# A change to a kernel

A Trainium2 kernel in raw Bass. Each change is traced through the code before it is run; then its result is given, and at the end why.

## The inputs

From the reference program:

~~~python
kernel_name = 'mk_cond_resid_d2_seqx_r2_135c8f'
~~~

The reference program's inputs, by name, type and shape:

~~~text
x: float32 [64, 128, 2048]
itok_B_0_15: int32 [64]
itok_B_78_3631: int32 [64]
L0_cond_weights: float32 [16, 128, 128]
L1_cond_log_dt: float32 [128]
L1_cond_C: float32 [128, 64, 2]
L1_cond_log_A_real: float32 [128, 64]
L1_cond_A_imag: float32 [128, 64]
L1_cond_D: float32 [128]
~~~

## The kernel

This version passes the check below. Parts that the changes do not touch are left out, as marked.

~~~python
import math
from contextlib import ExitStack
from itertools import accumulate
from typing import NamedTuple
import concourse.bass as bass
from concourse import mybir
F32 = mybir.dt.float32
F16 = mybir.dt.float16
I32 = mybir.dt.int32
U8 = mybir.dt.uint8
ALU = mybir.AluOpType
ACT = mybir.ActivationFunctionType
P = 128
NB, H, T = 64, 128, 2048
NC = 16
NM = 64
Q = 256
NJ = T // Q
HT = H // 2
NS = 9
US = 8.0
KS = 256.0
ROUND = 1.5 * 2.0 ** 23
TWO_PI_HI = 6.28125
TWO_PI_LO = 2 * math.pi - TWO_PI_HI
LN2_HI = 0.693359375
LN2_LO = math.log(2.0) - LN2_HI
KROW = 3 * P
MUL, ADD, SUB = ALU.mult, ALU.add, ALU.subtract
HALF = T // 2
UNIT = 512
TAPS = 29
PIECES = 5
RUNUP = 20
LENGTHS = 8
WAVES = 5
WIDE = 12
H1 = 4 * WIDE
NBW = NB // 2
FIRST = 35
XS, WS, STAGES = 6, 6, 8
MIXED = [3, 3, 3, 3, 2, 3, 3, 3, 2, 3]
LATER = len(MIXED)
QUARTERS = {2: (1, 1, 1, 1, 1, 1, 1, 1), 3: (2, 1, 2, 1, 2, 1, 2, 1)}
GS, LS = 8, 4
class Slot(NamedTuple):
    wide: bool
    first: int
    part: int
    made: bool
SLOTS = [Slot(True, 4 * i, 0, True) for i in range(WIDE)]
for i in range(H // 2 - 2 * WIDE):
    SLOTS.append(Slot(False, H1 + 2 * i, 0, True))
    if i % 3 == 2 and i // 3 < WIDE:
        SLOTS.append(Slot(True, 4 * (i // 3), 1, False))
NSL = len(SLOTS)
TABS, PAIR_OF, SLOT_OF = [], [], []
for s, sl in enumerate(SLOTS):
    TABS.append([])
    for k in range(2 if sl.wide else 1):
        TABS[s].append(len(PAIR_OF))
        PAIR_OF.append(sl.first // 2 + k)
        SLOT_OF.append(s)
MADE_NO = list(accumulate([0] + [int(SLOTS[s].made) for s in SLOT_OF]))
GT_AT = [t % 2 if t < 2 * WIDE else t % 4 for t in range(len(PAIR_OF))]
TOEP_AT = [t % 4 if s < LATER + 1 else (t - 2 * LATER - 2 + 4) % 8 for t, s in enumerate(SLOT_OF)]
ROW_AT = [s % 3 if s < WIDE else (s + 3) % 4 for s in range(NSL)]
ST_NO = [sum(SLOTS[r].wide == SLOTS[s].wide for r in range(s)) for s in range(NSL)]
X_AT = [n % XS if n < NBW else n % (XS // 2) for n in range(NB)]
STAGE_AT = [m % STAGES if m < 2 * NBW else m % (STAGES // 2) for m in range(2 * NB)]
MIX_AT = [[[] for _ in range(8)] for _ in range(NSL + 2)]
for c, number in enumerate(MIXED):
    n0 = FIRST + 1 + sum(MIXED[:c])
    quarters = [(n, k) for n in range(n0, n0 + number) for k in range(4)]
    for k in range(8):
        for _ in range(QUARTERS[number][k]):
            MIX_AT[c][k].append(quarters.pop(0))
def before(places, i):
    last = [j for j in range(i) if places[j] == places[i]]
    return last[-1] if last else None
def uses(places, i):
    return places[:i].count(places[i])
def u_bank(s, q):
    return 4 + (q % 2 if s <= LATER else q)
def u_bank_before(s, q):
    for r, p in ((r, p) for r in range(s, -1, -1) for p in range(3, -1, -1)):
        if (r, p) < (s, q) and u_bank(r, p) == u_bank(s, q):
            return r, p
    return None
def ap(t, offset, dims, parts=P, first=0):
    width = 1
    for n in t.shape[1:]:
        width *= n
    return bass.AP(t, offset + first * width, [[width, parts]] + [list(d) for d in dims])
def build(nc, x, cond, length, w_in, log_dt, c_in, log_a, a_im, d_in, out):
    u_wide = nc.dram_tensor("u_wide", [H1, 2, P, UNIT], F32, kind="Internal")
    u_full = nc.dram_tensor("u_full", [H - H1, P, HALF], F32, kind="Internal")
    k_dram = nc.dram_tensor("k_scratch", [H, 2, KROW], F16, kind="Internal")
    g_dram = nc.dram_tensor("g_scratch", [H1 // 2, P, 4 * Q], F16, kind="Internal")
    ctx = ExitStack()
    with ctx:
        def sb(name, shape, dt, where=ctx):
            return where.enter_context(nc.sbuf_tensor(name, shape, dt))
        def sem(name):
            return ctx.enter_context(nc.semaphore(name))
        cond_sb = sb("cond_sb", [1, NB], I32)
        len_i = sb("len_i", [P, 3], I32)
        len_f = sb("len_f", [P, 4], F32)
        row_i = sb("row_i", [P, 1], I32)
        row_p = sb("row_p", [P, 1], I32)
        row_f = sb("row_f", [P, 1], F32)
        pad = sb("pad", [P, 8], F32)
        d_col = sb("d_col", [P, 1], F32)
        act_in = sb("act_in", [P, 1], F32)
        ident = sb("ident", [P, P], F32)
        eyes = sb("eyes", [P, 2, NM], F16)
        lam_v = sb("lam_v", [P, H, 2, 2], F16)
        mask = sb("mask", [P, 4 * Q], U8)
        mask_w = sb("mask_w", [P, 2, UNIT], U8)
        a_re, a_imt = (sb(f"alpha_{n}", [P, H, 16], F32) for n in ("re", "im"))
        b_re, b_imt = (sb(f"beta_{n}", [P, H, 16], F32) for n in ("re", "im"))
        mixing = ExitStack()
        w_f = sb("w_f", [P, NC, H], F32, mixing)
        w_buf = [sb(f"w_buf{i}", [P, H], F32, mixing) for i in range(WS)]
        x_f = [sb(f"x_f{i}", [P, T], F32, mixing) for i in range(XS // 2)]
        mixing.close()
        later = ExitStack()
        st_full = [sb(f"st_full{i}", [P, 4 * UNIT], F16, later) for i in range(2)]
        sb("w_pad", [P, WS * H], F32, later)
        u_row3 = [sb("u_row3", [P, T], F32, later)]
        toep_later = [sb(f"toep{i}", [P, 2, 2, Q], F16, later) for i in range(4, 8)]
        gt_later = [sb(f"gt_sb{i}", [P, 2, 2, 2, P], F16, later) for i in range(2, 4)]
        later.close()
        sb("mixing_bytes", [P, (NC + WS) * H + XS // 2 * T], F32)
        stage = [sb(f"stage{i}", [P, HALF], F32) for i in range(STAGES // 2)]
        early = ExitStack()
        mask_i = sb("mask_i", [P, Q], I32, early)
        sb("early_pad", [P, T - Q], F32, early)
        stage += [sb(f"stage{i}", [P, HALF], F32, early) for i in range(STAGES // 2, STAGES)]
        x_f += [sb(f"x_f{i}", [P, T], F32, early) for i in range(XS // 2, XS)]
        early.close()
        u_row = [sb(f"u_row{i}", [P, T], F32) for i in range(3)] + u_row3
        u_t = [sb(f"u_t{i}", [P, 4, 2, UNIT], F16) for i in range(3)]
        making = ExitStack()
        waves = sb("waves", [P, 2 * NS + 1, H], F32, making)
        turns = waves[:, NS:2 * NS, :]
        wide = [sb(f"wide{i}", [P, NS, H], F32, making) for i in range(4)]
        turns_r = wide[3]
        ex = [sb(f"ex{i}", [P, 2, H], F32, making) for i in range(3)]
        ex_i = sb("ex_i", [P, 2, H], I32, making)
        nat = [sb(f"nat{i}", [P, 2 * P], F32, making) for i in range(3)]
        logs = sb("logs", [P, 2, H], F32, making)
        exps = sb("exps", [P, 2, H], F32, making)
        pw_re, pw_im = (sb(f"pw_{n}", [P, NS, H], F32, making) for n in ("re", "im"))
        making.close()
        tables = ExitStack()
        st_wide = [sb(f"st_wide{i}", [P, 4 * UNIT], F16, tables) for i in range(2)]
        g_x = [sb(f"g_x{i}", [P, 2, Q], F32, tables) for i in range(2)]
        g_y = sb("g_y", [P, 2, Q], F32, tables)
        g_sb = [sb(f"g_sb{i}", [P, 2, 2, Q], F16, tables) for i in range(GS)]
        gt_sb = [sb(f"gt_sb{i}", [P, 2, 2, 2, P], F16, tables) for i in range(2)] + gt_later
        lam_sb = [sb(f"lam_sb{i}", [P, 2, 2, 2, NM], F16, tables) for i in range(LS)]
        toep = [sb(f"toep{i}", [P, 2, 2, Q], F16, tables) for i in range(4)] + toep_later
        tables.close()
        sb("tables_bytes", [P, 11776], F32)
        shaping = ExitStack()
        k_lhs = sb("k_lhs", [P, H, 16], F32, shaping)
        tmp_t = sb("tmp_t", [P, 256], F32, shaping)
        p2 = sb("p2", [P, NS], F32, shaping)
        quarter_turn = sb("quarter_turn", [P, 1], F32, shaping)
        ai, cr, ci, dec, e_re, omega, cycles, freq = (
            sb(n, [P, H], F32, shaping) for n in ("ai", "cr", "ci", "dec", "e_re", "omega", "cycles", "freq"))
        s_re, s_im, k_a, k_b, c_top = (sb(n, [P, H], F32, shaping) for n in ("s_re", "s_im", "k_a", "k_b", "c_top"))
        k_zero = sb("k_zero", [P, 1], F32, shaping)
        k_head = sb("k_head", [P, 2, P], F16, shaping)
        k_body = [sb(f"k_body{k}", [16, 2, HT, 16], F16, shaping) for k in range(2)]
        shaping.close()
        outs = ExitStack()
        x_t = [sb(f"x_t{i}", [P, 4, UNIT], F16, outs) for i in range(2)]
        o_sb = [sb(f"o_sb{i}", [P, 2, UNIT], F32, outs) for i in range(4)]
        outs.close()
        sb("shaping_bytes", [P, H * 16 + 256 + NS + 1 + 13 * H + 1 + P + 2 * HT * 16], F32)
        bank = ctx.enter_context(nc.psum_tensor("bank", [P, 8, 512], F32))
        s_in = [sem(f"s_in{i}") for i in range(5)]
        s_const, s_tr, s_dve, s_pool = (sem(n) for n in ("s_const", "s_tr", "s_dve", "s_pool"))
        s_turn, s_wave, s_abs = (sem(n) for n in ("s_turn", "s_wave", "s_abs"))
        s_tab, s_msk, s_zero, s_masks = (sem(n) for n in ("s_tab", "s_msk", "s_zero", "s_masks"))
        s_km, s_kh, s_kl, s_kd = (sem(n) for n in ("s_km", "s_kh", "s_kl", "s_kd"))
        s_x = [sem(f"s_x{i}") for i in range(XS)]
        s_w = sem("s_w")
        s_mm, s_mq, s_ev, s_evd = (sem(n) for n in ("s_mm", "s_mq", "s_ev", "s_evd"))
        s_us = [sem(f"s_us{i}") for i in range(STAGES)]
        s_row = [[sem(f"s_row{i}_{h}") for h in range(4)] for i in range(4)]
        s_store = [sem(f"s_store{i}") for i in range(4)]
        s_t = [sem(f"s_t{i}") for i in range(8)]
        s_ut, s_uh, s_ul = (sem(n) for n in ("s_ut", "s_uh", "s_ul"))
        s_gx, s_gs, s_gh, s_g, s_go, s_lam, s_lamd = (
            sem(n) for n in ("s_gx", "s_gs", "s_gh", "s_g", "s_go", "s_lam", "s_lamd"))
        s_gt = [sem(f"s_gt{i}") for i in range(4)]
        s_gst = [sem(f"s_gst{i}") for i in range(GS)]
        s_gl = [sem(f"s_gl{i}") for i in range(GS)]
        s_st, s_sth, s_stl = (sem(n) for n in ("s_st", "s_sth", "s_stl"))
        s_xt, s_tz = sem("s_xt"), sem("s_tz")
        s_out, s_y, s_ov = (sem(n) for n in ("s_out", "s_y", "s_ov"))
        block = ctx.enter_context(nc.Block())
        class Chain:
            def __init__(self, eng, s):
                self.eng, self.s, self.n = eng, s, 0
            def __call__(self, ins):
                ins.then_inc(self.s, 1)
                self.n += 1
                self.eng.wait_ge(self.s, self.n)
        def slots(body):
            for c in range(NSL + 2):
                body(c)
        def has(c):
            return 0 <= c < NSL
        def wait(eng, s, value):
            if value > 0:
                eng.wait_ge(s, value)
        def batch_mixed(eng, n):
            if n < FIRST:
                eng.wait_ge(s_mm, n + 1)
            else:
                eng.wait_ge(s_mq, 4 * (n - FIRST + 1))
        def stage_free(eng, m):
            wait(eng, s_us[STAGE_AT[m]], 32 * uses(STAGE_AT, m))
        def stages_landed(eng, buffers, batches):
            for b in buffers:
                eng.wait_ge(s_us[b], 32 * STAGE_AT[:2 * batches].count(b))
        def mixing_over(eng):
            eng.wait_ge(s_mq, 4 * (NB - FIRST))
        def width(s):
            return NBW if SLOTS[s].wide else NB
        def groups(s):
            return 2 if SLOTS[s].wide else 4
        def channels(s):
            return 4 if SLOTS[s].wide else 2
        def at(s, j):
            g = groups(s)
            return (j % g * (NJ // g) + j // g) * width(s)
        def state_tile(s):
            return (st_wide if SLOTS[s].wide else st_full)[ST_NO[s] % 2]
        def st_at(s, h, part):
            w = NJ * width(s)
            return (2 * h + part) * w
        def state(s, part, j):
            w = NJ * width(s)
            return ap(state_tile(s), part * w + at(s, j), [[2 * w, channels(s)], [1, width(s)]])
        def new_state(s, j):
            return ap(bank, at(s, j - 1), [[NJ * width(s), channels(s)], [1, width(s)]])
        def u_at(s, h, tb, part, g):
            if SLOTS[s].wide:
                return 2 * UNIT * h + UNIT * part + 2 * P * tb + P * g
            return 2 * UNIT * (2 * h + tb) + UNIT * part + P * g
        def x_at(s, h, tb, g):
            if SLOTS[s].wide:
                return UNIT * h + 2 * P * tb + P * g
            return UNIT * (2 * h + tb) + P * g
        def tab(s, h):
            return TABS[s][h // 2], h % 2
        def lam_by_dve(s):
            return s < WIDE
        def backward(half):
            return half.rearrange("p (b t) -> p b t", t=P)[:, :, ::-1]
        def backward_to(half):
            return half.rearrange("p (b t) -> p b t", t=P)
        def loads_of_g(t):
            return sum(not SLOTS[SLOT_OF[r]].made for r in range(t % GS, t + 1, GS))
        def quarter_place(n, k):
            return stage[STAGE_AT[2 * n + k // 2]][:, UNIT * (k % 2):UNIT * (k % 2 + 1)]
        def store_last(eng, j, v):
            eng.wait_ge(s_ov, 4 * NSL - 1 + v)
            dst = bass.AP(out.tensor, (H - 1) * T + j * HALF + v * UNIT, [[H * T, NB], [1, UNIT]])
            eng.dma_start(dst, o_sb[3][j * NB:(j + 1) * NB, v, :]).then_inc(s_store[3], 16)
        @block.sync
        def _(sp):
            sp.dma_start(cond_sb[:, :], cond.rearrange("(a b) -> a b", a=1)).then_inc(s_in[3], 16)
            sp.dma_start(w_f[:, :, :], w_in.rearrange("s c d -> c s d")).then_inc(s_in[2], 16)
            def load_x(n):
                last = before(X_AT, n)
                if last is not None:
                    batch_mixed(sp, last)
                sp.dma_start(x_f[X_AT[n]][:, :], x[n, :, :]).then_inc(s_x[X_AT[n]], 16)
            def store_half(n, j):
                if n < FIRST:
                    sp.wait_ge(s_ev, 2 * n + j + 1)
                else:
                    sp.wait_ge(s_ev, 2 * n + j + 1)
                    sp.wait_ge(s_evd, 2 * (n - FIRST) + j + 1)
                b = STAGE_AT[2 * n + j]
                dst = bass.AP(u_wide, ((n // NBW * 4 + 2 * j) * NBW + n % NBW) * UNIT,
                              [[2 * P * UNIT, H1], [NBW * UNIT, 2], [1, UNIT]])
                sp.dma_start(dst, stage[b][0:H1, :].rearrange("p (a t) -> p a t", t=UNIT)).then_inc(s_us[b], 16)
                dst = bass.AP(u_full, (j * NB + n) * HALF, [[P * HALF, H - H1], [1, HALF]])
                sp.dma_start(dst, stage[b][H1:H, :]).then_inc(s_us[b], 16)
            def load_u(s, h):
                b, last = ROW_AT[s], before(ROW_AT, s)
                if SLOTS[s].wide:
                    if last is not None:
                        sp.wait_ge(s_ov, 4 * last + h + 1)
                    src = bass.AP(u_wide, ((SLOTS[s].first + h) * 2 + SLOTS[s].part) * (P * UNIT), [[UNIT, P], [1, UNIT]])
                    sp.dma_start(u_row[b][:, UNIT * h:UNIT * (h + 1)], src).then_inc(s_row[b][h], 16)
                else:
                    if last is not None:
                        sp.wait_ge(s_ov, 4 * last + 2 * h + 2)
                    src = bass.AP(u_full, (SLOTS[s].first - H1 + h) * (P * HALF), [[HALF, P], [1, HALF]])
                    sp.dma_start(u_row[b][:, HALF * h:HALF * (h + 1)], src).then_inc(s_row[b][h], 16)
            def load_toeplitz(s):
                for t in TABS[s]:
                    b, last = TOEP_AT[t], before(TOEP_AT, t)
                    if last is not None:
                        sp.wait_ge(s_out, 4 * (SLOT_OF[last] + 1))
                    src = bass.AP(k_dram, PAIR_OF[t] * (4 * KROW), [[1, P], [KROW, 4], [1, Q]])
                    sp.dma_start(toep[b][:, :, :, :].rearrange("p h a t -> p (h a) t"), src).then_inc(s_t[b], 16)
            def load_g(s):
                for t in TABS[s]:
                    b = t % GS
                    sp.wait_ge(s_out, 4 * (SLOT_OF[t - GS] + 1))
                    if SLOT_OF[t - GS] < WIDE:
                        sp.wait_ge(s_gst[b], 16 * ((t - GS) // GS + 1))
                    kept = PAIR_OF[t]
                    sp.wait_ge(s_gst[kept % GS], 16 * (kept // GS + 1))
                    sp.dma_start(g_sb[b][:, :, :, :].rearrange("p h a t -> p (h a t)"), g_dram[PAIR_OF[t], :, :])\
                        .then_inc(s_gl[b], 16)
            def transpose_g(s):
                for t in TABS[s]:
# ... lines 328 to 330 left out
                    sp.sem_inc(s_go, 1)
                    if SLOTS[s].made:
                        sp.wait_ge(s_g, 4 * (MADE_NO[t] + 1))
                    else:
                        sp.wait_ge(s_gl[t % GS], 16 * loads_of_g(t))
                    sp.sem_inc(s_go, 1)
                    for lo in (0, NM):
                        sp.dma_start(gt_sb[b][:, :, :, :, lo:lo + NM].rearrange("p h a b m -> p (h a b) m"),
                                     g_sb[t % GS][NM - lo:P - lo, :, :, :].rearrange("p h a t -> p (h a t)"),
                                     transpose=True).then_inc(s_gt[b], 16)
                    if s < WIDE:
                        sp.dma_start(g_dram[PAIR_OF[t], :, :], g_sb[t % GS][:, :, :, :].rearrange("p h a t -> p (h a t)"))\
                            .then_inc(s_gst[t % GS], 16)
            def store_out(s, v):
                o = 2 * (s % 2) + v // 2
                if SLOTS[s].wide:
                    sp.wait_ge(s_ov, 4 * s + v + 1)
                    dst = bass.AP(out.tensor, SLOTS[s].part * NBW * H * T + (SLOTS[s].first + v) * T,
                                  [[UNIT, 4], [H * T, NBW], [1, UNIT]])
                    sp.dma_start(dst, o_sb[o][:, v % 2, :]).then_inc(s_store[o], 16)
                elif v % 2 == 1:
                    sp.wait_ge(s_ov, 4 * s + v + 1)
                    for j in range(2):
                        dst = bass.AP(out.tensor, (SLOTS[s].first + v // 2) * T + j * HALF, [[H * T, NB], [1, HALF]])
                        sp.dma_start(dst, o_sb[o][j * NB:(j + 1) * NB, :, :].rearrange("p g t -> p (g t)"))\
                            .then_inc(s_store[o], 16)
# ... lines 357 to 366 left out
            for n in range(FIRST):
# ... lines 368 to 370 left out
                if n == LENGTHS:
                    lengths = length.rearrange("(b a) -> b a", a=1)
                    for j in range(2):
                        sp.dma_start(len_i[j * NB:(j + 1) * NB, 0:1], lengths,
                                     allow_slow_non_contiguous=True).then_inc(s_in[4], 16)
                    for part in range(2):
                        for j in range(4):
                            sp.dma_start(len_i[j * NBW:(j + 1) * NBW, 1 + part:2 + part],
                                         lengths[part * NBW:(part + 1) * NBW, :],
                                         allow_slow_non_contiguous=True).then_inc(s_in[4], 16)
                    sp.dma_start(d_col[:, :], d_in.rearrange("(h a) -> h a", a=1)).then_inc(s_in[4], 16)
                if n == FIRST - 2:
# ... lines 383 to 396 left out
            def mixing_slot(c):
                for k in range(8):
# ... lines 399 to 413 left out
                    for n, q in MIX_AT[c][k]:
                        if q % 2 == 1:
                            store_half(n, q // 2)
                        if q == 3 and n + 3 < NB:
                            load_x(n + 3)
            def slot(c):
# ... lines 420 to 433 left out
                if has(c - 2):
                    if (c - 2) == NSL - 1:
                        for v in range(2):
                            store_last(sp, 0, v)
                    else:
                        for v in (2, 3) if c > LATER else (3,):
                            store_out(c - 2, v)
                if has(c + 2):
                    for h in range(channels(c + 2) // 2, channels(c + 2)):
                        load_u(c + 2, h)
                    load_toeplitz(c + 2)
                    if not SLOTS[c + 2].made:
                        load_g(c + 2)
                if has(c - 1):
# ... lines 448 to 450 left out
            for o in range(4):
                sp.wait_ge(s_store[o], 32 * (NSL // 2) + 32 * (o == 3))
        @block.gpsimd
        def _(pool):
# ... lines 455 to 470 left out
            PORTIONS = [(h, z) for h in range(2) for z in range(2)]
# ... lines 472 to 487 left out
            def outer_lo(t):
                m = MADE_NO[t]
                pool.wait_ge(s_gh, m + 1)
                for h, z in PORTIONS:
                    part = slice(z * P, (z + 1) * P)
                    pool.tensor_tensor(out=g_sb[t % GS][:, h, 1, part], in0=g_x[m % 2][:, h, part],
                                       in1=g_sb[t % GS][:, h, 0, part], op=SUB).then_inc(s_g, 1)
            def make_lambda(t):
                pool.wait_ge(s_st, 7 * (SLOT_OF[t - LS] + 1))
                for h, a in PORTIONS:
                    pool.tensor_tensor(out=lam_sb[t % LS][:, h, a, :, :], in0=eyes[:, :, :],
                                       in1=ap(lam_v, 8 * PAIR_OF[t] + 4 * h + 2 * a, [[1, 2], [0, NM]]), op=MUL)\
                        .then_inc(s_lam, 1)
            def weights(n):
                sel = pool.value_load(cond_sb[0:1, n:n + 1], min_val=0, max_val=NC - 1)
                if n >= WS:
                    batch_mixed(pool, n - WS)
                pool.tensor_tensor(out=w_buf[n % WS][:, :], in0=ap(w_f, sel * H, [[1, H]]), in1=ident[:, :], op=ADD)\
                    .then_inc(s_w, 1)
            do2 = Chain(pool, s_pool)
            pool.wait_ge(s_in[2], 16)
            pool.wait_ge(s_in[3], 16)
            for n in range(FIRST + 1 + MIXED[0]):
                if n == TAPS + 4:
                    pool.wait_ge(s_tab, 1)
# ... lines 513 to 534 left out
            def slot(c):
                if c == LATER:
# ... lines 537 to 540 left out
                    pool.sem_inc(s_zero, 1)
                if has(c + 2) and SLOTS[c + 2].made:
                    for t in TABS[c + 2]:
                        outer(t)
                if has(c + 1) and not lam_by_dve(c + 1):
                    for t in TABS[c + 1]:
                        make_lambda(t)
                if c + 1 < LATER:
                    n0 = FIRST + 1 + sum(MIXED[:c + 1])
                    for n in range(n0, n0 + MIXED[c + 1]):
                        weights(n)
                if has(c + 2) and SLOTS[c + 2].made:
                    for t in TABS[c + 2]:
                        outer_lo(t)
            slots(slot)
        @block.tensor
        def _(pe):
            pe.wait_ge(s_const, 2)
            for _ in range(RUNUP):
                pe.matmul(bank[:, 0, 0:P], ident[:, :], ident[:, :], start=True, stop=True)
            def taps(piece, b):
                if piece == 0:
                    pe.wait_ge(s_tab, 1)
                if piece < PIECES - 1:
                    for h in range(32):
                        last = pe.matmul(bank[0:16, b, h * 16:(h + 1) * 16], k_lhs[:, 32 * piece + h, :],
                                         b_re[:, 32 * piece + h, :], start=True, stop=True)
                else:
                    last = pe.matmul(bank[:, b, 0:1], c_top[:, :], b_re[:, 0, 0:1], start=True, stop=True)
                last.then_inc(s_km, 1)
            def x_loaded(n):
                pe.wait_ge(s_x[X_AT[n]], 16 * (uses(X_AT, n) + 1))
                pe.wait_ge(s_w, n + 1)
            for n in range(FIRST):
# ... lines 575 to 587 left out
                for k in (1, 2, 3, 0):
                    if k == 0 and 0 <= piece < PIECES:
                        pe.wait_ge(s_kl, piece + 1)
                    last = pe.matmul(bank[:, 4 * (n % 2) + k, :], w_buf[n % WS][:, :],
                                     x_f[X_AT[n]][:, k * 512:(k + 1) * 512], start=True, stop=True)
                last.then_inc(s_mm, 1)
            def mix(n, k):
                i = n - FIRST
                if k == 0:
                    x_loaded(n)
                if k % 2 == 0:
                    pe.wait_ge(s_ev, 2 * n + k // 2)
                else:
                    wait(pe, s_evd, 2 * i + k // 2)
                pe.matmul(bank[:, 6 + k % 2, :], w_buf[n % WS][:, :], x_f[X_AT[n]][:, k * 512:(k + 1) * 512],
                          start=True, stop=True).then_inc(s_mq, 1)
            def transpose_u(s, k):
                q = k // 4
                if SLOTS[s].wide:
                    h, tb, g = q, k // 2 % 2, k % 2
                else:
                    h, tb, g = q // 2, q % 2, k % 4
                b = ROW_AT[s]
                if k % (16 // channels(s)) == 0:
                    loads = sum(ROW_AT[r] == b and channels(r) > h for r in range(s + 1))
                    pe.wait_ge(s_row[b][h], 16 * loads)
                if k % 4 == 0:
# ... lines 615 to 624 left out
            SPLIT = ((0, 0), (1, 0), (0, 1))
            def inputs_to_state(s):
# ... lines 627 to 630 left out
                for h in range(channels(s)):
# ... lines 632 to 635 left out
                    for m, (tb, (a, b)) in enumerate((tb, ab) for tb in range(2) for ab in SPLIT):
                        last = pe.matmul(to, gt_sb[GT_AT[t]][:, hh, a, 1 - tb, :],
                                         ap(u_t[s % 3], u_at(s, h, tb, b, 0), [[1, cols]]),
                                         start=(m == 0 and fresh), stop=(m == 5), skip_group_check=True)
                last.then_inc(s_st, 1)
            def advance(s, j):
                if j == 1:
                    if lam_by_dve(s):
                        pe.wait_ge(s_lamd, TABS[s][-1] + 1)
                    else:
                        pe.wait_ge(s_lam, 4 * (TABS[s][-1] + 1 - 2 * WIDE))
                pe.wait_ge(s_sth, 7 * s + j)
                pe.wait_ge(s_stl, 7 * s + j)
                for h in range(channels(s)):
                    t, hh = tab(s, h)
                    for m, (a, b) in enumerate(SPLIT):
                        last = pe.matmul(ap(bank, h * NJ * width(s) + at(s, j), [[1, width(s)]]),
                                         lam_sb[t % LS][:, hh, a, :, :].rearrange("p k m -> p (k m)"),
                                         ap(state_tile(s), st_at(s, h, b) + at(s, j), [[1, width(s)]]),
                                         start=False, stop=(m == 2), skip_group_check=True)
                last.then_inc(s_st, 1)
            def taps_part(s, k, between):
# ... lines 658 to 666 left out
                first = k % 2 == 0
                begin = True
                for tb in range(2):
                    for a in range(2):
                        for b in range(2 - a):
                            pe.matmul(bank[:, y, col + tb * P + NM:col + Q], ap(u_t[s % 3], u_at(s, h, tb, a, gr), [[1, P]]),
                                      tp[:, hh, b, NM:Q - tb * P], start=first, stop=False, skip_group_check=True)
                            if begin:
                                between(2 * k)
                            first = begin = False
                    for b in range(2):
                        pe.matmul(bank[:, y, col + tb * P:col + tb * P + NM], ap(x_t[s % 2], x_at(s, h, tb, gr), [[1, P]]),
                                  tp[:, hh, b, 0:NM], start=False, stop=False, skip_group_check=True)
            def states_part(s, k, between):
                h, gr = k // groups(s), k % groups(s)
# ... lines 682 to 687 left out
                for m, (a, b) in enumerate(SPLIT):
                    last = pe.matmul(bank[:, y, col:col + Q], ap(state_tile(s), st_at(s, h, a) + gr * P, [[1, P]]),
                                     g_sb[t % GS][:, hh, b, :], start=False, stop=(m == 2), skip_group_check=True)
                    if m == 0:
                        between(2 * k + 1)
# ... lines 693 to 702 left out
            def slot(c):
                def between(k):
                    if has(c + 1):
                        transpose_u(c + 1, k)
                if c == WIDE:
                    pe.wait_ge(s_zero, 2)
                for k in range(8):
                    if k == 2 and has(c):
                        inputs_to_state(c)
                    if has(c - 1):
                        taps_part(c - 1, k, between)
                        states_part(c - 1, k, between)
                    else:
                        between(2 * k)
                        between(2 * k + 1)
                    for n, q in MIX_AT[c][k]:
                        mix(n, q)
                    if has(c) and k >= 2:
                        advance(c, k - 1)
            slots(slot)
        @block.scalar
        def _(act):
            act.wait_ge(s_const, 2)
            act.activation(act_in[:, :], ident[:, 0:1], ACT.Copy)
            def waves_of_turns():
                act.wait_ge(s_turn, 1)
                act.activation(waves[:, 0:NS, :], turns, ACT.Sin, scale=6.283185)
                act.activation(waves[:, 2 * NS, :], waves[:, NS, :], ACT.Sin, scale=3.1415925).then_inc(s_abs, 1)
                act.wait_ge(s_abs, 1)
                act.activation(turns, turns, ACT.Abs).then_inc(s_abs, 1)
                act.wait_ge(s_abs, 2)
                act.activation(turns, turns, ACT.Sin, scale=-6.283185, bias=quarter_turn[:, 0:1])\
                    .then_inc(s_wave, 1)
            def taps_hi(piece, b):
                act.wait_ge(s_km, piece + 1)
                half = slice(32 * (piece % 2), 32 * (piece % 2) + 32)
                act.activation(k_body[piece // 2][:, 0, half, :].rearrange("p h a -> p (h a)"),
                               bank[0:16, b, :], ACT.Copy).then_inc(s_kh, 1)
            def g_hi(t):
                act.wait_ge(s_gs, 4 * MADE_NO[t] + 4)
                if t >= GS:
                    act.wait_ge(s_out, 4 * (SLOT_OF[t - GS] + 1))
                    if SLOT_OF[t - GS] < WIDE:
                        act.wait_ge(s_gst[t % GS], 16 * ((t - GS) // GS + 1))
                act.activation(g_sb[t % GS][:, :, 0, :], g_x[MADE_NO[t] % 2][:, :, :], ACT.Copy).then_inc(s_gh, 1)
            def mix_evac(n, k):
                act.wait_ge(s_mq, 4 * (n - FIRST) + k + 1)
                stage_free(act, 2 * n + k // 2)
                act.activation(backward_to(quarter_place(n, k)), backward(bank[:, 6, :]), ACT.Copy).then_inc(s_ev, 1)
# ... lines 752 to 767 left out
            def u_hi(s, q):
                act.wait_ge(s_ut, 4 * s + q + 1)
                if q == 0:
                    wait(act, s_out, 4 * (s - 2))
                act.activation(u_t[s % 3][:, q, 0, :], bank[:, u_bank(s, q), :], ACT.Copy, scale=US).then_inc(s_uh, 1)
            def fold_toeplitz(s):
                for t in TABS[s]:
                    b = TOEP_AT[t]
                    act.wait_ge(s_t[b], 16 * (uses(TOEP_AT, t) + 1))
                    act.activation(toep[b][0:NM, :, :, 0:NM].rearrange("p h a t -> p (h a) t"),
                                   toep[b][NM:P, :, :, 0:NM].rearrange("p h a t -> p (h a) t"), ACT.Copy)\
                        .then_inc(s_tz, 1)
            def state_hi(s, j):
                act.wait_ge(s_st, 7 * s + j)
                if j == 1:
                    wait(act, s_out, 4 * (s - 1))
                act.activation(state(s, 0, j), new_state(s, j), ACT.Copy).then_inc(s_sth, 1)
            def out_evac(s, v):
                o = 2 * (s % 2) + v // 2
                act.wait_ge(s_out, 4 * s + v + 1)
                if v % 2 == 0:
                    wait(act, s_store[o], 32 * (s // 2))
                act.activation(o_sb[o][:, v % 2, :], bank[:, 2 + v % 2, :], ACT.Copy, scale=1.0 / (US * KS))\
                    .then_inc(s_y, 1)
# ... lines 792 to 796 left out
            def slot(c):
                steps = [(0.0, "s", c - 1, 7), (0.1, "u", c, 3), (0.2, "o", c - 2, 3), (0.3, "g", c + 2, 0),
                         (2.0, "u", c + 1, 0), (2.1, "o", c - 1, 0), (2.2 if c > LATER else 6.5, "t", c, 0),
                         (2.6, "s", c, 1), (3.0, "s", c, 2), (3.9, "u", c + 1, 1), (4.0, "s", c, 3),
                         (4.1, "o", c - 1, 1), (5.0, "s", c, 4), (6.0, "s", c, 5), (6.1, "u", c + 1, 2),
                         (7.0, "s", c, 6), (7.1, "o", c - 1, 2)]
                steps += [(k + 0.95, "m", n, q) for k in range(8) for n, q in MIX_AT[c][k] if q % 2 == 0]
                for _, what, of, k in sorted(steps, key=lambda step: step[0]):
                    if what == "m":
                        mix_evac(of, k)
                    elif has(of):
# ... lines 808 to 813 left out
                        elif what == "t":
                            fold_toeplitz(of)
                        elif SLOTS[of].made:
                            for t in TABS[of]:
                                g_hi(t)
# ... lines 819 to 822 left out
        def _(dve):
            do = Chain(dve, s_dve)
            def ts(o, a, s1, s2, op0, op1=None):
                do(dve.tensor_scalar(o, a, s1, s2, op0, op1) if op1 else dve.tensor_scalar(o, a, s1, None, op0))
            def tt(o, a, b, op):
                do(dve.tensor_tensor(out=o, in0=a, in1=b, op=op))
            def stt(o, a, s, b, op0, op1):
                do(dve.scalar_tensor_tensor(out=o, in0=a, scalar=s, in1=b, op0=op0, op1=op1))
            def exponential(o, v, k, r, p, ki):
                ts(r, v, 88.0, -87.0, ALU.min, ALU.max)
                ts(k, r, 1 / math.log(2.0), ROUND, MUL, ADD)
                ts(k, k, ROUND, None, SUB)
                stt(r, k, -LN2_HI, r, MUL, ADD)
                stt(r, k, -LN2_LO, r, MUL, ADD)
                ts(p, r, 1 / 5040, None, MUL)
                for d in (720, 120, 24, 6, 2, 1):
                    stt(p, p, 1 / d, r, ADD, MUL)
                ts(ki, k, 127.0, 2.0 ** 23, ADD, MUL)
                stt(o, p, 1.0, ki.bitcast(F32), ADD, MUL)
            def rsqrt(y, d, t):
                ts(y.bitcast(I32), d.bitcast(I32), -0.5, float(0x5F3759DF), MUL, ADD)
                for _ in range(3):
                    tt(t, y, y, MUL)
                    tt(t, t, d, MUL)
                    ts(t, t, -0.5, 1.5, MUL, ADD)
                    tt(y, y, t, MUL)
# ... lines 849 to 895 left out
            def complex_mul(o_re, o_im, x_re, x_im, y_re, y_im):
                tt(t1, x_re, y_re, MUL)
                tt(t2, x_im, y_im, MUL)
                tt(o_re, t1, t2, SUB)
                tt(t1, x_re, y_im, MUL)
                tt(t2, x_im, y_re, MUL)
                tt(o_im, t1, t2, ADD)
# ... lines 903 to 956 left out
            def product(dst, p1, f1, p2_, f2, op, z0, z, hn):
                for h0 in range(0, H, hn):
                    def v(t, o):
                        return ap(t, h0 * 16 + o, [[16, hn], [1, z]])
                    def fac(t, o):
                        return ap(t, o + h0, [[1, hn], [0, z]])
                    tmp = ap(tmp_t, 0, [[z, hn], [1, z]])
                    tt(v(dst, z0), v(p1, 0), fac(*f1), MUL)
                    tt(tmp, v(p2_, 0), fac(*f2), MUL)
                    tt(v(dst, z0), v(dst, z0), tmp, op)
# ... lines 967 to 983 left out
            for kind in range(3):
                do(dve.tensor_copy(len_f[:, kind:kind + 1], len_i[:, kind:kind + 1]))
                ts(row_p[:, :], row_i[:, :], HALF if kind == 0 else HALF + UNIT, None, ALU.bitwise_and)
                do(dve.tensor_copy(row_f[:, :], row_p[:, :]))
                tt(len_f[:, kind:kind + 1], len_f[:, kind:kind + 1], row_f[:, :], SUB)
                for g in range(2 if kind else 4):
                    to = mask_w[:, kind - 1, g * Q:(g + 1) * Q] if kind else mask[:, g * Q:(g + 1) * Q]
                    ts(len_f[:, 3:4], len_f[:, kind:kind + 1], float(-g * Q), None, ADD)
                    ts(to, mask_i[:, :], len_f[:, 3:4], None, ALU.is_ge)
# ... lines 993 to 1006 left out
            def mix_evac(n, k):
                dve.wait_ge(s_mq, 4 * (n - FIRST) + k + 1)
                stage_free(dve, 2 * n + k // 2)
                dve.tensor_copy(backward_to(quarter_place(n, k)), backward(bank[:, 7, :])).then_inc(s_evd, 1)
            def make_lambda(s):
                for t in TABS[s]:
                    if t >= LS:
                        dve.wait_ge(s_st, 7 * (SLOT_OF[t - LS] + 1))
                    dve.tensor_tensor(out=ap(lam_sb[t % LS], 0, [[P, 4], [NM, 2], [1, NM]]),
                                      in0=ap(eyes, 0, [[0, 4], [NM, 2], [1, NM]]),
                                      in1=ap(lam_v, 8 * PAIR_OF[t], [[2, 4], [1, 2], [0, NM]]), op=MUL).then_inc(s_lamd, 1)
            def u_lo(s, q):
                dve.wait_ge(s_uh, 4 * s + q + 1)
                t = u_t[s % 3]
                dve.scalar_tensor_tensor(out=t[:, q, 1, :], in0=bank[:, u_bank(s, q), :], scalar=US,
                                         in1=t[:, q, 0, :], op0=MUL, op1=SUB).then_inc(s_ul, 1)
            def state_lo(s, j):
                dve.wait_ge(s_sth, 7 * s + j)
                dve.tensor_tensor(out=state(s, 1, j), in0=new_state(s, j), in1=state(s, 0, j), op=SUB).then_inc(s_stl, 1)
            def first_half(s, part):
                if part == 0:
                    dve.wait_ge(s_ul, 4 * s + 4)
                    wait(dve, s_out, 4 * (s - 1))
                    if s < 2:
                        dve.wait_ge(s_kd, 80)
                to = slice(NM, P) if part == 0 else slice(0, NM)
                dve.tensor_copy(x_t[s % 2][to, :, :], u_t[s % 3][NM:P, :, part, :]).then_inc(s_xt, 1)
            def overlay(s, v):
                dve.wait_ge(s_y, 4 * s + v + 1)
                at = 4 * (s % 2) + v
                dve.memset(pad[0:1, at:at + 1], 0.0)
                where = mask_w[:, SLOTS[s].part, :] if SLOTS[s].wide else mask[:, UNIT * (v % 2):UNIT * (v % 2 + 1)]
                dve.copy_predicated(o_sb[2 * (s % 2) + v // 2][:, v % 2, :].rearrange("p (b t) -> p b t", t=P),
                                    where.rearrange("p (b t) -> p b t", t=P),
                                    backward(u_row[ROW_AT[s]][:, UNIT * v:UNIT * (v + 1)])).then_inc(s_ov, 1)
            make_lambda(0)
            u_lo(0, 0)
# ... lines 1044 to 1068 left out
_INS = ["x", "itok_B_0_15", "itok_B_78_3631", "L0_cond_weights", "L1_cond_log_dt", "L1_cond_C",
        "L1_cond_log_A_real", "L1_cond_A_imag", "L1_cond_D"]
def kernel(**inputs):
# ... lines 1072 to 1074 left out
    from concourse.bass_utils import run_bass_kernel_spmd as _run
    nc = _bacc.Bacc("TRN2", target_bir_lowering=False, num_devices=1)
    arrays, args = {}, []
    for name in _INS:
        a = _np.ascontiguousarray(inputs[name])
        arrays[f"in_{name}"] = a
        args.append(nc.dram_tensor(f"in_{name}", a.shape, _mybir.dt.from_np(a.dtype), kind="ExternalInput").ap())
    shape = arrays["in_x"].shape
    args.append(nc.dram_tensor("out_0", shape, _mybir.dt.float32, kind="ExternalOutput").ap())
# ... lines 1084 to 1087 left out
~~~

## The check

Each version is built for the chip and then run in the instruction-level simulator with its race detector on. The run must end, and the outputs must be finite and agree with the reference within bounds. A version can fail by a data race, a semaphore race, a deadlock, NaN or inf, wrong values, a read of memory that it has not written, or a refusal by the build. The simulator fills memory that was never written with NaN and refuses most reads of bytes that still belong to an earlier tile.

## Change 1, to the kernel above

~~~diff
--- before.py
+++ after.py
@@ -34,12 +34,12 @@
 RUNUP = 20
 LENGTHS = 8
 WAVES = 5
-WIDE = 12
+WIDE = 15
 H1 = 4 * WIDE
 NBW = NB // 2
 FIRST = 35
 XS, WS, STAGES = 6, 6, 8
-MIXED = [3, 3, 3, 3, 2, 3, 3, 3, 2, 3]
+MIXED = [3, 3] + [2] * 11
 LATER = len(MIXED)
 QUARTERS = {2: (1, 1, 1, 1, 1, 1, 1, 1), 3: (2, 1, 2, 1, 2, 1, 2, 1)}
 GS, LS = 8, 4
@@ -51,8 +51,8 @@
 SLOTS = [Slot(True, 4 * i, 0, True) for i in range(WIDE)]
 for i in range(H // 2 - 2 * WIDE):
     SLOTS.append(Slot(False, H1 + 2 * i, 0, True))
-    if i % 3 == 2 and i // 3 < WIDE:
-        SLOTS.append(Slot(True, 4 * (i // 3), 1, False))
+    if i % 2 == 1 and i // 2 < WIDE:
+        SLOTS.append(Slot(True, 4 * (i // 2), 1, False))
 NSL = len(SLOTS)
 TABS, PAIR_OF, SLOT_OF = [], [], []
 for s, sl in enumerate(SLOTS):
@@ -64,7 +64,7 @@
 MADE_NO = list(accumulate([0] + [int(SLOTS[s].made) for s in SLOT_OF]))
 GT_AT = [t % 2 if t < 2 * WIDE else t % 4 for t in range(len(PAIR_OF))]
 TOEP_AT = [t % 4 if s < LATER + 1 else (t - 2 * LATER - 2 + 4) % 8 for t, s in enumerate(SLOT_OF)]
-ROW_AT = [s % 3 if s < WIDE else (s + 3) % 4 for s in range(NSL)]
+ROW_AT = [s % 3 if s < WIDE else (s - WIDE + 3) % 4 for s in range(NSL)]
 ST_NO = [sum(SLOTS[r].wide == SLOTS[s].wide for r in range(s)) for s in range(NSL)]
 X_AT = [n % XS if n < NBW else n % (XS // 2) for n in range(NB)]
 STAGE_AT = [m % STAGES if m < 2 * NBW else m % (STAGES // 2) for m in range(2 * NB)]
~~~

### Trace

1. The hunks, in order.
 - `WIDE` 12→15, so `H1` is 60. This moves the split of `u_wide`, `u_full`, `g_dram` and `stage` rows, plus every `2 * WIDE` and `s < WIDE` test.
 - `MIXED` becomes 3,3 and eleven 2s, so `LATER` is 13. This touches `MIX_AT`, `TOEP_AT`, `u_bank` and the weights schedule.
 - The second wide parts follow every second full slot (`i % 2 == 1`).
 - `ROW_AT` uses `s - WIDE + 3` after the wide run.

2. Slot list. There are 15 wide slots, then 34 full ones (i = 0..33), with 15 wide parts after i = 1, 3, ..., 29. That gives `NSL` = 64, as before (12+40+12). i = 31 gives 15 and i = 33 gives 16, both refused by `i // 2 < WIDE`, so slot 63 is full with `first` = 60+66 = 126. `store_last` writes row H-1 from `o_sb[3]`. Slot 63 is odd and full, so that still matches. Every channel is covered once per part.

3. Does mixing still reach all batches? 6+22 = 28 and 35+1+28 = 64 = `NB`. The old sum was also 28. `QUARTERS[2]` sums to 8 = 2 batches × 4, so each pop list empties. Pool's prologue makes weights 0..38, and slot 0 makes 39..41 for group 1. The last group is 62, 63, made in slot 11 under `c + 1 < LATER`. Ring of 6: `weights(63)` waits for batch 57, in an earlier group. No circle there.

4. Mixing banks. `mix` uses banks 6 and 7 up to slot 12. During slot 12 the PE transposes inputs of slot 13, and `s <= LATER` puts those in 4 and 5. Slot 14 takes 4..7 during slot 13, after the last mix in program order. The bank wait itself is partly in left-out lines of `transpose_u`.

5. `ROW_AT`. s = 12, 13, 14 → 0, 1, 2; s = 15 → 3; 16 → 0; 17 → 1; 18 → 2. Predecessors of 16, 17, 18 are 12, 13, 14, four slots back. The old expression would give slot 15 buffer 18 % 4 = 2, the buffer of slot 14; the new one gives the fresh row. `load_u` waits `4 * last + h + 1` or `4 * last + 2 * h + 2`, which covers the overlays of the same columns for either kind of `last`.

6. Does row 3 land in live mixing bytes? `u_row3` lies over `x_f[0]`. Slot 15 is loaded at c = 13 = `LATER`, one slot after the last mixing slot. `LATER` = `WIDE` - 2, the relation of 10 and 12, and the first full slot sits there too. The wait on mixing stands in left-out lines of `slot`.

7. `TOEP_AT`. Slots 0..13 hold t = 0..27 on four buffers. Slot 14: t = 28 → (28-26-2+4) = 4 and 29 → 5, then 30 → 6, 31 → 7, 32 → 0 with predecessor 24 (slot 12). The load of slot 17 at c = 15 waits `s_out` ≥ 52, reached in PE slot 13. No deadlock. Folding uses `uses`, which follows the list.

8. `GT_AT`. t = 28, 29 → 0, 1; 30 → 2, 31 → 3; 32, 33 → 0, 1. Previously t = 24, 25 took 0 and 1, so the new buffers are now met at slot `WIDE` itself, two slots sooner relative to `WIDE`. They lie over `x_f[2]`. Could this transpose precede the end of mixing? Its place in `slot` and lines of `transpose_g` are left out. Loading all-batch full rows at c = 13 comes on the same SP queue; a transpose of slot 15 at c = 14 would follow it. Nothing printed shows an early one.

9. Table rings. A later period F, F, W has four tabs in three slots. `lam_sb` t-4 is three slots back: t = 32 waits `s_st` ≥ 7*15. `advance` waits `4 * (TABS[s][-1] + 1 - 2 * WIDE)`, t = 30 giving 4, matching Pool's first four increments. `g_sb` t-8 is six slots back in steady state.

10. Reload of `g_sb`. Slot 17 has t = 32, 33, whose `PAIR_OF` is 0, 1, the numbers they were stored under. `load_g` waits for slot 12's output, the store of t = 24 (`s_gst[0]` ≥ 64) and the store of pair 0 (≥ 16). `g_dram` has 30 rows; the last kept pair is 29. `loads_of_g` counts from the new list.

11. Stores from rows 0:60 and 60:128. These are DMAs, which are not bound to a compute engine's start quadrant by anything in the kernel. Each half still adds 32 to `s_us`. `u_full` has 68 channels; slot 63 reads indices 66 and 67. In bounds.

12. Zeroed states. `st_full` is first used at slot 15; PE waits `s_zero` ≥ 2 at `c == WIDE`, and Pool increments at `c == LATER`, 13. Output stores: each slot adds 32 to its two semaphores, 32*32 each at the end, so the closing waits hold.

13. Weighing. No fault follows from the printed lines. The riskiest new access is the transpose of t = 30 into `gt_later`; the closest guard printed is `LATER` = 13 lying before slot 15, with part of the wait unseen. The forecast is a pass.

Verdict before the run: it passes the check (chance of passing: 80 in 100).

### Result

The version passed the check. It also gave the right result on a Trainium2 chip.

## Why change 1 passed

A near version deadlocked:

~~~text
DeadlockException: Deadlock detected!
simulate(): machine quiescent with 21 timeline(s) still parked — deadlock:
  core 0 I-1102: parked on SemWait { wait: SyncWait { sync_type: semaphore, id: 204, ant_name: Some("s_ov"), wait_mode: sem_ge_imm, wait_value: Some(58), wait_reg: None }, receive_overhead_ns: 0 }
  core 0 I-21400: parked on SemWait { wait: SyncWait { sync_type: semaphore, id: 167, ant_name: Some("s_ut"), wait_mode: sem_ge_imm, wait_value: Some(61), wait_reg: None }, receive_overhead_ns: 4 }
[cut]
~~~

From that version to this one:

~~~diff
--- before.py
+++ after.py
@@ -65,5 +65,5 @@
 GT_AT = [t % 2 if t < 2 * WIDE else t % 4 for t in range(len(PAIR_OF))]
 TOEP_AT = [t % 4 if s < LATER + 1 else (t - 2 * LATER - 2 + 4) % 8 for t, s in enumerate(SLOT_OF)]
-ROW_AT = [s % 3 if s < WIDE else (s + 3) % 4 for s in range(NSL)]
+ROW_AT = [s % 3 if s < WIDE else (s - WIDE + 3) % 4 for s in range(NSL)]
 ST_NO = [sum(SLOTS[r].wide == SLOTS[s].wide for r in range(s)) for s in range(NSL)]
 X_AT = [n % XS if n < NBW else n % (XS // 2) for n in range(NB)]
~~~

The place where the near version breaks is the switch from three row buffers to four at slot `WIDE`. `load_u` makes a row wait for the overlays of its buffer's previous holder, and rows are loaded two slots ahead.

In the near version, `(s + 3) % 4` gives slot 15 the value 18 % 4 = 2, which is also slot 14's 14 % 3. `load_u(15, 0)` then waits `4 * last + 2 * h + 2` = 58 on `s_ov`, as parked I-1102 shows. That needs two overlays of slot 14. Its outputs come from `taps_part(c - 1, ...)` at c = 15, but at c = 14 the PE must first transpose slot 15's row, which has not been loaded. The ACT wait `s_ut` ≥ 4*15+0+1 = 61 (I-21400) parks behind it. The engines are likely SP and ACT; the message does not name them.

`(s - WIDE + 3) % 4` gives slot 15 buffer 3, which has no earlier holder and so no wait. Slots 16, 17 and 18 reuse 0, 1 and 2, last held four slots back by 12, 13 and 14, whose overlays do not depend on the row being loaded. In the starting kernel `WIDE` = 12 is a multiple of 4, so both expressions agree there. The rule comes from the code, and the message agrees.

The trace in hindsight. Step 5 decided it: it found slot 15 on slot 14's buffer under the old expression and on the fresh row under the new one. It did not follow the old choice to the deadlock, and step 13 ranked a different access as riskiest.

Step 12 is false in "32*32 each at the end": `32 * (NSL // 2) + 32 * (o == 3)` makes `s_store[3]` wait for 1056, since `store_last` splits the last row's half-row stores further; the other three wait for 1024.

Steps 4, 6, 8 and 12 rested partly on left-out lines: the bank wait, the wait on mixing, the place of `transpose_g` and one of the two `s_zero` increments. The simulator pass settles these for that run, and the chip gave the right result too.

To carry over. When a constant that marks where a buffer rotation changes its modulus is altered, recompute the first indices after the switch; an offset that worked because the old constant was a multiple of the new modulus can land on the slot just before and make a prefetch wait on work behind itself.
